# A change to a kernel

A Trainium2 kernel in raw Bass. Each change is traced through the code before it is run; then its result is given, and at the end why.

## The inputs

From the reference program:

~~~python
kernel_name = 'mk_seq_postln_d4_jaxref_r8_6b11e8'
~~~

The reference program's inputs, by name, type and shape:

~~~text
L0_attn_x: float32 [4, 512, 128]
L0_attn_time_decay: float32 [128, 1]
L0_attn_time_first: float32 [128, 1]
L0_attn_time_mix: float32 [1, 1, 128]
L0_attn_Wk: float32 [128, 128]
L0_attn_Wv: float32 [128, 128]
L0_attn_Wr: float32 [128, 128]
L0_attn_Wo: float32 [128, 128]
L0_ffn_W: float32 [8, 128, 128]
L0_ffn_b: float32 [8, 128]
L0_ffn_logits: float32 [8]
L0_ffn_u: float32 [8]
L1_attn_Wq: float32 [8, 8]
L1_attn_Wk: float32 [8, 8]
L1_attn_Wv: float32 [8, 8]
L1_attn_W_out: float32 [128, 128]
L1_attn_b_out: float32 [128]
L1_ffn_gate_w: float32 [8, 128]
L1_ffn_gate_b: float32 [8]
L1_ffn_w1: float32 [8, 128, 176]
L1_ffn_b1: float32 [8, 176]
L1_ffn_w3: float32 [8, 128, 176]
L1_ffn_b3: float32 [8, 176]
L1_ffn_w2: float32 [8, 176, 128]
L1_ffn_b2: float32 [8, 128]
L1_ffn_sw1: float32 [128, 176]
L1_ffn_sb1: float32 [176]
L1_ffn_sw3: float32 [128, 176]
L1_ffn_sb3: float32 [176]
L1_ffn_sw2: float32 [176, 128]
L1_ffn_sb2: float32 [128]
L2_attn_wq: float32 [128, 128]
L2_attn_wk: float32 [128, 128]
L2_attn_wv: float32 [128, 128]
L2_attn_wo: float32 [128, 128]
L2_ffn_ln1_w: float32 [128]
L2_ffn_ln2_w: float32 [128]
L2_ffn_wqkv: float32 [192, 128]
L2_ffn_wo: float32 [128, 128]
L2_ffn_gate_w: float32 [8, 128]
L2_ffn_w13: float32 [8, 512, 128]
L2_ffn_w2: float32 [8, 128, 256]
L3_attn_Wq: float32 [128, 128]
L3_attn_bq: float32 [128]
L3_attn_Wk: float32 [128, 32]
L3_attn_bk: float32 [32]
L3_attn_Wv: float32 [128, 32]
L3_attn_bv: float32 [32]
L3_attn_Wo: float32 [128, 128]
L3_attn_bo: float32 [128]
L3_attn_slopes: float32 [16]
L3_ffn_ln1_g: float32 [128]
L3_ffn_ln1_b: float32 [128]
L3_ffn_w1: float32 [512, 128]
L3_ffn_b1: float32 [512]
L3_ffn_ln2_g: float32 [512]
L3_ffn_ln2_b: float32 [512]
L3_ffn_w2: float32 [128, 512]
L3_ffn_b2: float32 [128]
~~~

## The kernel

This version passes the check below. Parts that the changes do not touch are left out, as marked.

~~~python
# ... lines 1 to 4 stand in the diff
F32 = mybir.dt.float32
BF16 = mybir.dt.bfloat16
ALU = mybir.AluOpType
ACT = mybir.ActivationFunctionType
AX_X = mybir.AxisListType.X
AX_XY = mybir.AxisListType.XY
P = 128
NB = 4
T = 512
NT = T // P
H = 16
HD = P // H
GH = 4
NG = H // GH
PARTS = 3
STACK = HD * PARTS * PARTS
ALIBI = 2 * PARTS
# ... lines 22 to 26 left out
FLT_MAX = 3.0e38
# ... lines 28 to 35 left out
LAYERS = [
    dict(phase=L1_ATTN, kv=H, scale=P ** -0.5, causal=False, rope=None, alibi=False),
    dict(phase=L2_ATTN, kv=H, scale=HD ** -0.5, causal=True, rope=0, alibi=False),
    dict(phase=L2_GQA, kv=NG, scale=HD ** -0.5, causal=True, rope=1, alibi=False),
    dict(phase=L3_ATTN, kv=NG, scale=1.0, causal=True, rope=None, alibi=True),
]
PREP_USES = [5 if c["rope"] is not None else 3 for c in LAYERS]
PREP_BASE = [sum(NB * n for n in PREP_USES[:i]) for i in range(4)]
# ... lines 44 to 46 left out
ST_ITEMS = [_CAUSAL if c["causal"] else _WHOLE for c in LAYERS]
S_ITEMS = [[(NT - 1 - t, js) for t, js in _CAUSAL] if c["causal"] else _WHOLE for c in LAYERS]
NI = [len(x) for x in S_ITEMS]
ITEM_BASE = [sum(NB * NG * n for n in NI[:i]) for i in range(4)]
S_ORDER = [[0, 1, 5] * 5 + [1] if n == 16 else ([0, 1, 5] * 4)[:n] for n in NI]
def s_back(L, i):
    order = S_ORDER[L] + S_ORDER[L][:i]
# ... lines 54 to 59 stand in the diff
    chain = next(c for c in CHAINS if L in c)
    at = chain.index(L)
    before = chain[at - 1] if at else None
    after = chain[at + 1] if at + 1 < len(chain) else None
    is_first, is_last = isinstance(b, int) and b == 0, isinstance(b, int) and b == NB - 1
    last_block = None if is_first and before is None else (before, NB - 1) if is_first else (L, b - 1)
    next_block = None if is_last and after is None else (after, 0) if is_last else (L, b + 1)
    prev = (L, b, g - 1) if g else last_block and (*last_block, NG - 1)
    follow = (L, b, g + 1) if g < NG - 1 else next_block and (*next_block, 0)
    ahead = (L, b, g + 2) if g < 2 else next_block and (*next_block, g - 2)
    return prev, follow, ahead, next_block if g == 0 else None, last_block
# ... lines 71 to 74 left out
FEEDS = {0: L1_MOE, 2: L2_MOE}
# ... lines 76 to 78 left out
def score_passes(L, b, g, i):
    ahead = neighbours(L, b, g)[2]
    if L and is_first(b) and g == 0 and any(L == c[0] for c in CHAINS):
        todo = [((L, 0, 1), k) for k in range(FIRST_S, NI[L])] + [(ahead, k) for k in range(NI[L])]
        twice = len(todo) - NI[L]
        return todo[2 * i:2 * i + 2] if i < twice else todo[twice + i:twice + i + 1]
    return [(ahead, i)] if ahead and i < NI[ahead[0]] else []
# ... lines 86 to 93 left out
EARLIER = dict(norm=(2, 1), stats2=(2, 1), norm2=(2, 3), xt=(2, 6), out=(2, 7))
# ... lines 95 to 107 left out
FFN_BANKS = [(0, 1, 5, 2)] + [(0, 1, 2, 3)] * (NB - 1)
TERNARY_ABS_AT, TERNARY_SUM_AT, TERNARY_AT, SLOPES_AT = (2, 0), (2, 1), (2, 8), (3, 12)
ROUTE = {
    0: dict(logits={(2, 1, 6): 0, (2, 3, 8): 1, (3, 2, 9): 2}, maxes={(2, 1, 8): 0, (2, 3, 9): 1, (3, 2, 10): 2},
# ... lines 112 to 118 left out
            scatter={(2, 2): [(0, 0, 4)], (2, 3): [(0, 4, 8)], (3, 0): [(1, 0, 4)], (3, 1): [(1, 4, 8)], (3, 3): [(2, 0, 8)]}),
    2: dict(logits={(2, 1, 6): 0, (2, 3, 8): 1, (3, 2, 9): 2}, maxes={}, exp={},
# ... lines 121 to 125 left out
            scatter={(2, 2): [(0, 0, 3)], (2, 3): [(0, 3, 6)], (3, 0): [(0, 6, 8), (1, 0, 2)], (3, 1): [(1, 2, 8)], (3, 3): [(2, 0, 8)]}),
# ... lines 127 to 135 left out
SUM_TILE = {L1_MOE: {38: (0, 0), 39: (0, 1), 50: (1, 0), 51: (1, 1)}, L2_MOE: {31: (0, 0), 32: (0, 1), 44: (1, 0), 45: (1, 1)}}
# ... lines 137 to 142 left out
GATHER_FIRST = {L1_MOE: (4, 8), L2_MOE: (2, 5)}
LEFT_S = {1: list(range(6, 11)), 3: list(range(11))}
SECOND_STATS_ITEM, SECOND_NORM_ITEM, SECOND_XT_ITEM = {3: {0: 0, 1: 1}}, {3: 5}, {3: 9}
START_ROUTED_SUM, START_ROUTED_STATS = {(1, 2): (2, 0), (1, 3): (2, 1), (3, 1): (3, 0), (3, 2): (3, 1)}, {(1, 4): 0, (1, 5): 1, (3, 3): 0, (3, 4): 1}
START_ROUTED_NORM, START_ROUTED_XT, START_ROUTED_OUT = {(1, 9): 2, (3, 8): 3}, {(2, 2): 2, (3, 9): 3}, {(2, 3): 2, (3, 10): 3}
UP_BANKS = (0, 1, 3)
GROUPS, GROUP_BLOCKS = 2, 2
# ... lines 150 to 164 left out
QUAD = [q for p in ROUTED for q in quads_of(p)]
ROUTED_NO = [sum(x[1] is not None for x in QUAD[:q]) for q in range(len(QUAD) + 1)]
# ... lines 167 to 170 left out
def is_routed(q):
    return QUAD[q][1] is not None
def group_no(q):
    return ROUTED.index(QUAD[q][0]) * GROUPS + QUAD[q][1]
def part_no(p, b):
    return ROUTED.index(p) * NB + b
# ... lines 177 to 187 left out
def rows_landed(rq):
    counts = [x[3] for x in QUAD if x[1] is not None]
# ... lines 190 to 199 left out
for _n, _w in [("decay", 1), ("first", 1), ("mix", 1), ("ln1_w", 1), ("ln2_w", 1), ("bq", 1), ("bk", 1),
# ... lines 201 to 220 left out
def end_at(L, b):
    return EARLIER if is_last(b) and any(L == c[-1] for c in CHAINS) else LATER
def at_least(eng, sem, count):
    if isinstance(count, int) and count <= 0:
        return
    eng.wait_ge(sem, count)
def build(nc, d):
    ctx = ExitStack()
    with ctx:
        def sb(name, shape, dt=F32):
            return ctx.enter_context(nc.sbuf_tensor(name, shape, dt))
        def sem(name):
            return ctx.enter_context(nc.semaphore(name))
        bank = [ctx.enter_context(nc.psum_tensor(f"bank{i}", [P, T], F32)) for i in range(8)]
# ... lines 235 to 238 left out
        XT = sb("XT", [P, NB * T])
        XTS = sb("XTS", [P, T])
        WC = sb("WC", [P, W_TOTAL])
        CC = sb("CC", [P, C_TOTAL])
        RC = sb("RC", [P, R_TOTAL])
        ident = sb("ident", [P, P])
# ... lines 245 to 250 stand in the diff
        picked = picked_buf[:, :].rearrange("p (t k e) -> p t k e", k=2, e=E)
        WSEL, BSEL = picked_buf[:, 0:P], picked_buf[:, P:2 * P]
        tables = sb("tables", [P, 2, 2, T])
        MW = sb("MW", [P, max(E * SLAB[L2_MOE], NGATE * SLAB[L1_MOE])])
        MW1 = MW[:, 0:16 * P]
        hidden_bias = sb("hidden_bias", [NGATE * BIAS_ROWS, BIAS_COLS])
# ... lines 257 to 275 left out
        PT = [sb(f"PT{i}", [P, GH, T]) for i in range(2)]
        M = [sb(f"M{i}", [P, NT * GH]) for i in range(2)]
        MR = sb("MR", [P, NT * GH])
        MS = [sb(f"MS{i}", [P, NT, PARTS, GH], BF16) for i in range(2)]
# ... lines 280 to 330 left out
        XST = [PT[0][:, i, :] for i in range(2)]
        AS = [PT[0][:, 2 + i // 2, i % 2 * HID2:(i % 2 + 1) * HID2] for i in range(3)]
        strips = PT[0][:, 2:4, :].rearrange("p a b -> p (a b)")
        GATED_HALF = [strips[:, i * HIDDEN[L1_MOE]:(i + 1) * HIDDEN[L1_MOE]] for i in range(5)]
        HH = [PT[1][:, i // 2, i % 2 * HID2:(i % 2 + 1) * HID2] for i in range(4)]
        HT = [PT[1][:, 2 + i, :] for i in range(2)]
        XM0, XM, KM, KE = (PT[0][:, i, :] for i in range(4))
        SG, KV, RWKV, KF1 = (PT[1][:, i, :] for i in range(4))
# ... lines 339 to 348 left out
        HG = [PT[0][:, :, :], MW1.rearrange("p (a b) -> p a b", a=NT)]
        HT2 = PT[1]
# ... lines 351 to 361 left out
        ld_c, ld_w0 = sem("load_first"), sem("load_l0_weights")
        ld_x, ld_0, ld_w, ld_1, ld_t, ld_m1, ld_m2, ld_f = (sem("load_" + n) for n in
                                                            ("x", "l0", "weights", "l1", "tables", "moe1", "moe2", "ffn"))
        pool_const = sem("pool_const")
        pool_passed, pe_passed, dve_passed = sem("pool_passed"), sem("pe_passed"), sem("dve_passed")
        y_ready, y_added, var_ready, rstd_ready, normed, x_saved, xt_ready, xt_evac, out_done = (sem(n) for n in (
            "pe_y", "dve_y_added", "dve_var", "pool_rstd", "dve_normed", "pool_x_saved", "pe_xt", "act_xt", "dma_out"))
        z_sem, z2_sem, sel_ready, xm0_ready, xm_ready, kvr_ready, km_ready, ke_ready, rwkv_ready = (sem(n) for n in (
            "act_z", "dve_z", "dve_sel", "pool_xm0", "dve_xm", "pe_kvr", "dve_km", "act_ke", "dve_rwkv"))
        c0a, c0b, sg_ready = sem("act_cols0"), sem("dve_cols0"), sem("act_sigmoid")
        kv_ready, kf_ready, wkv_ready, gated, pick_ready = (sem(n) for n in ("dve_kv", "pool_kf", "dve_wkv", "pool_gated", "dve_pick"))
        (late_xm, late_k, late_km, late_ke, late_r, late_sg, late_v, late_kv, late_scan, late_den, late_num, late_inv, late_rwkv,
         late_y, late_added, late_var, late_rstd, late_n, late_xt_ready, late_xt, late_x) = (sem(n) for n in (
             "pool_late_xm", "pe_late_k", "dve_late_km", "act_late_ke", "pe_late_r", "act_late_tanh", "pe_late_v", "dve_late_kv",
             "dve_late_scan", "pool_late_den", "pool_late_num", "dve_late_inv", "pool_late_rwkv", "pe_late_y", "dve_late_added",
             "dve_late_var", "pool_late_rstd", "act_late_n", "pe_late_xt", "act_late_xt", "pool_late_x"))
        (proj_ready, prep_evac, parts_ready, parts_stored, v_placed, s_ready, max_done, m_split, mt_ready, m_evac,
         st_ready, exp_done, pv_done, o_evac, ot_ready, o_normed, ao_ready, ao_evac, xts_ready, alibi_rows) = (sem(n) for n in (
             "pe_proj", "prep_evac", "pool_parts", "dma_parts", "pool_v", "pe_scores", "dve_max", "dve_shift",
             "pe_shift", "act_shift", "pe_scores_t", "act_exp", "pe_pv", "act_o", "pe_o_t", "dve_o", "pe_ao", "act_ao",
# ... lines 382 to 387 stand in the diff
        lg_ready, gm_ready, ge_ready = sem("pe_logits"), sem("dve_gmax"), sem("act_gexp")
        ld_b, hidden_split, zx_ready = sem("load_hidden_bias"), sem("pool_hidden_bias"), sem("dve_shared")
        zeroed = sem("dma_zeroed")
        (picks_ready, rank_ready, slots_ready, tiles_ready, gidx_ready) = (sem(n) for n in (
            "dve_picks", "pe_rank", "dve_slots", "dve_tiles", "dve_gather_idx"))
        scattered = [sem(f"dma_scattered{i}") for i in range(GROUPS)]
        xs_landed = [sem(f"dma_xs{i}") for i in range(2)]
        ys_stored = [sem(f"dma_ys{i}") for i in range(2)]
        gathered = [sem(f"dma_gathered{i}") for i in range(2)]
        (xs_t, xst_ready, up_ready, half_ready, hh_ready, ht_ready, hte_ready, down_done, ys_ready) = (sem(n) for n in (
            "pe_xs_t", "act_xst", "pe_slot_up", "slot_half_hidden", "slot_hidden", "pe_slot_ht", "act_slot_ht", "pe_slot_down", "act_ys"))
        bias_split = sem("pool_up_bias")
        (qs_ready, qm_ready, fu_ready, fg_ready, fv_ready, fr_ready, fn_ready, ft_ready, ft_evac) = (sem(n) for n in (
# ... lines 401 to 424 left out
        def prep_uses(L):
            return ["q", "qs", "k", "ks", "v"] if LAYERS[L]["rope"] is not None else ["q", "k", "v"]
        def U(L, b, g):
            return (b + NB * L) * NG + g
        def half(L, b, g):
            return (b + NB * L) * 2 + g // 2
        def item(L, b, g, i=0):
            return (b * NG + g) * NI[L] + (ITEM_BASE[L] + i)
        def sequence(L, unit):
            for b in range(NB):
                for g in range(NG):
# ... lines 436 to 441 left out
        def prep_bank(L, b, what):
            if isinstance(b, int) and b == 0 and starts_chain(L):
                return bank[3 + "qkv".index(what)] if L == 0 else bank[7]
# ... lines 445 to 453 left out
        def q_from(L, t):
            return t * P if LAYERS[L]["causal"] else 0
        def k_to(L, t):
            return (t + 1) * P if LAYERS[L]["causal"] else T
        def masked_by_reduce(L, t):
            return LAYERS[L]["causal"] and k_to(L, t) > T // 2
        def v_slot(L, g, j):
            return g * GH + (0 if LAYERS[L]["kv"] == NG else j)
        def v_at(g):
            return (HD + 1) * (g % 2)
        def kv_slot(L, g, j):
            return g if LAYERS[L]["kv"] == NG else g * GH + j
        @block.sync
        def _(sp):
# ... lines 468 to 485 left out
            def later_loads(n):
                if n == 0:
                    sp.wait_ge(pool_const, 2)
                if n < 8:
                    for a in range(4 * (n % 4), 4 * (n % 4) + 4):
                        sp.dma_start(slots_x[n // 4].rearrange("(p a r) c -> p a (r c)", p=P, r=NT)[:, a, :], zeros).then_inc(zeroed, 16)
                    sp.dma_start(tables[:, n // 4, n // 2 % 2, n % 2 * (T // 2):(n % 2 + 1) * (T // 2)],
                                 d["tables"][n // 4, n // 2 % 2, :, n % 2 * (T // 2):(n % 2 + 1) * (T // 2)]).then_inc(ld_t, 16)
                    if n == 0:
                        sp.dma_start(slope[:, :], d["slopes"]).then_inc(ld_f, 16)
                    if n == 1:
# ... lines 497 to 502 stand in the diff
                    sp.wait_ge(ld_m1, LD_M1)
                    for e in range(NGATE):
                        sp.dma_start(MW[i:i + 1, e * SLAB[L1_MOE] + BIAS_AT:(e + 1) * SLAB[L1_MOE]].bitcast(BF16).rearrange("o (a b) -> o a b", b=BIAS_COLS),
                                     bias_split3[e * BIAS_ROWS:(e + 1) * BIAS_ROWS, i, :]).then_inc(ld_m1, 16)
                elif n - 8 < 3:
                    for e in range(3 * (n - 8), 3 * (n - 8) + 3):
                        at = slice(e * SLAB[L1_MOE], (e + 1) * SLAB[L1_MOE])
                        sp.dma_start(MW[:, at], d["m1_w"][:, at]).then_inc(ld_m1, 16)
            def store_parts(L, b):
                B = b + NB * L
                nk = LAYERS[L]["kv"] * HD
                for g in range(NG):
# ... lines 515 to 524 left out
            def load_stack(L, b, g):
                if not (L == 0 and isinstance(b, int) and b == 0):
                    if isinstance(b, int) and b == 0:
                        sp.wait_ge(st_ready, item(L - 1, NB - 1, g, NI[L - 1]))
                    else:
                        sp.wait_ge(st_ready, item(L, b - 1, g, NI[L]))
# ... lines 531 to 542 left out
            def routed_sp(p):
                for q, (layer, group, at, n) in enumerate(QUAD):
                    if layer != p or not is_routed(q):
                        continue
                    rq = ROUTED_NO[q]
                    if at == 0:
                        sp.wait_ge(tiles_ready, group_no(q) + 1)
                        sp.wait_ge(scattered[group], 16 * 2 * GROUP_TILES * (ROUTED.index(p) + 1))
# ... lines 551 to 554 left out
            def attention_sp(L):
                if LAYERS[L]["alibi"]:
# ... lines 557 to 562 left out
                    sp.dma_start(KS[STACK:STACK + ALIBI, 0:NG, :], d["kpos"]).then_inc(alibi_rows, 16)
# ... lines 564 to 568 left out
                def unit(L, b, g):
                    prev, follow, ahead, prep, end = neighbours(L, b, g)
                    if g == 0:
                        load_stack(L, b, 3)
                    if follow:
                        load_shift(*follow)
                    if prep:
                        store_parts(*prep)
                        load_stack(*prep, 0)
                    elif g >= 2 and ahead:
                        load_stack(ahead[0], ahead[1], g - 1)
                    if L == 0:
                        later_loads(b * NG + g)
# ... lines 582 to 595 left out
        def _(pool):
            g = nc.gpsimd
            def wait(sem, count):
                at_least(pool, sem, count)
# ... lines 600 to 605 left out
            g.iota(rev[:, :], pattern=[[-1, E]], base=E, channel_multiplier=0, allow_small_or_imprecise_dtypes=True)
            g.iota(chan_w[:, :], pattern=[[0, 1]], base=E * P, channel_multiplier=1, allow_small_or_imprecise_dtypes=True)
            g.memset(zeros, 0.0)
            g.iota(expert_no[:, :], pattern=[[1, E]], base=0, channel_multiplier=0, allow_small_or_imprecise_dtypes=True)
            g.iota(region[:, :], pattern=[[REGION, E]], base=0, channel_multiplier=0, allow_small_or_imprecise_dtypes=True)
            g.iota(slot_no[:, :], pattern=[[1, SLOT_TILES]], base=0, channel_multiplier=0, allow_small_or_imprecise_dtypes=True)
# ... lines 612 to 625 left out
            for gg in range(NG):
# ... lines 627 to 631 left out
            def post_root(p, b):
                n0 = norm_index(p, b)
                rstd(n0)
                if p == L2_GQA:
                    g.tensor_copy(blk(X1, b), YB[:, :, :].rearrange("p a b -> p (a b)")).then_inc(x_saved, 1)
            def post_save(p, b):
                pi = post_index(p, b)
                n0 = norm_index(p, b)
                if p in (L2_GQA, LAST):
                    return
                wait(normed, pi + 1) if len(NORMS[p]) == 1 else wait(var_ready, n0 + 2)
                if p in NEXT_BIAS:
                    if p == L0_MIX:
                        wait(sel_ready, 32)
                    bias = NEXT_BIAS[p]()
                    g.tensor_tensor(tiles(blk(X, b)), N1[:, :, :], bias.rearrange("p (a b) -> p a b", a=1).to_broadcast([P, NT, P]),
                                    ALU.add).then_inc(x_saved, 1)
                else:
                    g.tensor_copy(blk(X, b), N1[:, :, :].rearrange("p a b -> p (a b)")).then_inc(x_saved, 1)
                if len(NORMS[p]) == 2:
                    rstd(n0 + 1)
            def post(p, b):
                post_root(p, b)
                post_save(p, b)
# ... lines 656 to 672 left out
            def layer0_pool():
# ... lines 674 to 679 left out
                post_root(L0_MIX, 0)
                bonus(1)
                post_save(L0_MIX, 0)
# ... lines 683 to 685 left out
                prep_pool(0, 0, lambda: post_root(L0_MIX, 1))
                post_save(L0_MIX, 1)
# ... lines 688 to 729 left out
            def prep_pool(L, b, between=None):
                B = b + NB * L
                c = LAYERS[L]
                rope = c["rope"] is not None
                base = b * PREP_USES[L] + PREP_BASE[L]
                nk = c["kv"] * HD
                for i, (f, parts, n) in enumerate(((QF, PQ, P), (KF, PK, nk))):
                    x = "qk"[i]
                    if rope:
                        wait(prep_evac, base + 2 * i + 2)
                        g.tensor_tensor(f[0:n, :], RA[0:n, i, :], RB[0:n, i, :], ALU.add).then_inc(rotated, 1)
                        pool.drain()
                    else:
                        wait(prep_evac, base + i + 1)
                    wait(cast_done, B * 4 + 1 + CASTS[rope].index(x + "0" if rope else x))
# ... lines 745 to 747 left out
                    wait(cast_done, B * 4 + 1 + CASTS[rope].index(x + "1"))
                    pool.drain()
                    g.tensor_tensor(parts[0:n, 2, :], RA[0:n, i, :], parts[0:n, 1, :], ALU.subtract).then_inc(parts_ready, 1)
            def place_v(L, b, gg):
                c = LAYERS[L]
                n = GH if c["kv"] == H else 1
                wait(prep_evac, (b + 1) * PREP_USES[L] + PREP_BASE[L])
                wait(pv_done, (U(L, b, gg) - 3) * NT)
                g.tensor_copy(VA[:, :, gg * GH:gg * GH + n, v_at(gg):v_at(gg) + HD],
                              VST[:, :, gg * n * HD:(gg + 1) * n * HD].rearrange("p t (h e) -> p t h e", e=HD)
                              ).then_inc(v_placed, 1)
            def shift(L, b, gg):
                m = M[gg % 2][:, :].rearrange("p (t j) -> p t j", j=GH)
                r = MR[:, :].rearrange("p (t j) -> p t j", j=GH)
                to = MS[gg % 2]
                wait(max_done, item(L, b, gg, NI[L]))
                wait(mt_ready, U(L, b, gg) - 1)
                g.tensor_copy(to[:, :, 0, :], m)
                pool.drain()
                g.tensor_tensor(r, m, to[:, :, 0, :], ALU.subtract)
                pool.drain()
# ... lines 769 to 774 stand in the diff
                for gg in range(3):
                    place_v(L, 0, gg)
            def attention_pool(L):
                p = LAYERS[L]["phase"]
                if starts_chain(L):
# ... lines 780 to 786 stand in the diff
                    if prep:
                        prep_pool(*prep)
                    if L == 0 and b == 2 and gg == 0:
                        split_hidden_bias()
                    if L == 0 and (b, gg) == (0, 1):
                        late_save(0, 0)
# ... lines 793 to 799 left out
                    if p - 1 in ROUTED and is_first(b) and gg in (1, 3):
                        post_root(p - 1, 2 + gg // 2)
                    if p - 1 in ROUTED and is_first(b) and gg == 2:
                        post_save(p - 1, 2)
                    if gg == 1 and end:
                        post_root(LAYERS[end[0]]["phase"], end[1])
                    if gg == 2 and end:
                        post_save(LAYERS[end[0]]["phase"], end[1])
                    if gg == 2 and ahead:
                        place_v(ahead[0], ahead[1], 0)
                        place_v(ahead[0], ahead[1], 1)
                    if gg == 3 and ahead:
                        place_v(ahead[0], ahead[1], 2)
# ... lines 813 to 823 left out
                    if ahead:
                        shift(*ahead)
                    if L in ROUTE:
                        for part, first, end in ROUTE[L]["scatter"].get((b, gg), ()):
                            scatter(FEEDS[L], part, range(first, end))
                    if p - 1 in ROUTED and is_first(b) and gg == 1:
                        gather(p - 1, 3)
                    if p - 1 in ROUTED and is_first(b) and gg == 3:
                        post_save(p - 1, 3)
# ... lines 833 to 860 left out
            def scatter(p, b, some=range(2 * NT)):
                group = b // GROUP_BLOCKS
                before = LAYERS[BEFORE[p]]["phase"]
                rows = XG if p == L2_MOE else tiles(X[:, :], NB * NT)
                pool.wait_ge(slots_ready, part_no(p, b) + 1)
                pool.wait_ge(zeroed, 16 * 16 * GROUPS)
                if p == L1_MOE:
                    pool.wait_ge(x_saved, post_index(before, b) + 1)
                for n in some:
                    at, k = b * NT + n // 2, n % 2
                    g.indirect_dma_start(slots_x[group], bass.IndirectOffsetOnAxis(ap=IDXS[:, at, k:k + 1], axis=0),
                                         rows[:, at, :], None).then_inc(scattered[group], 16)
            def gather(p, b, some=range(2 * NT)):
                group = b // GROUP_BLOCKS
                no = ROUTED.index(p) * GROUPS + group
# ... lines 876 to 886 left out
            def routed_pool(p):
                post_root(LAYERS[BEFORE[p]]["phase"], NB - 1)
                post_save(LAYERS[BEFORE[p]]["phase"], NB - 1)
                scatter(p, 3)
                if p == L1_MOE:
                    split_up_bias()
                first, then = GATHER_FIRST[p]
                gather(p, 0)
                gather(p, 1, range(first))
                post_root(p, 0)
                gather(p, 1, range(first, then))
# ... lines 898 to 900 left out
                post_save(p, 0)
                for gg in range(3):
                    place_v(AFTER[p], 0, gg)
                post_root(p, 1)
                post_save(p, 1)
                shift(AFTER[p], 0, 0)
# ... lines 907 to 919 left out
            post_root(L3_ATTN, NB - 1)
            post_save(L3_ATTN, NB - 1)
            ffn_root(1)
            for b in range(2, NB):
                post_root(LAST, b - 2)
                ffn_root(b)
            post_root(LAST, NB - 2)
            post_root(LAST, NB - 1)
        @block.scalar
        def _(act):
# ... lines 930 to 947 left out
            a.activation(cols0[:, 3:4], cc("first"), ACT.Exp).then_inc(c0a, 1)
# ... lines 949 to 972 left out
            def prep_act(L, b, what):
                c = LAYERS[L]
                B = b + NB * L
                base = b * PREP_USES[L] + PREP_BASE[L]
                nk = c["kv"] * HD
                rope = c["rope"] is not None
# ... lines 979 to 982 left out
                if what == "xts":
                    act.wait_ge(xt_evac, post_index(c["phase"] - 1, b) + 1)
                    at_least(act, proj_ready, base)
                    a.activation(XTS[:, :], blk(XT, b), ACT.Copy).then_inc(xts_ready, 1)
                elif what == "v":
                    if c["alibi"]:
                        return
                    act.wait_ge(proj_ready, base + PREP_USES[L])
                    at_least(act, v_placed, B * NG)
                    a.activation(VST[:, :, 0:nk], tiles(prep_bank(L, b, "v")[:, :])[:, :, 0:nk], ACT.Copy).then_inc(prep_evac, 1)
                elif what in ("q", "k"):
                    act.wait_ge(proj_ready, base + i + 1)
# ... lines 995 to 1017 left out
            def ao_out(L, b):
                B = b + NB * L
                act.wait_ge(ao_ready, B + 1)
                at_least(act, y_ready, post_index(LAYERS[L]["phase"], b))
                a.activation(AOT[:, :], bank[6][:, :], ACT.Copy).then_inc(ao_evac, 1)
            def attention_act(L):
                c = LAYERS[L]
                p = c["phase"]
# ... lines 1026 to 1030 left out
                def unit(L, b, g):
                    u = U(L, b, g)
                    prev, follow, ahead, prep, end = neighbours(L, b, g)
                    for i, (kt, js) in enumerate(ST_ITEMS[L]):
                        q0 = q_from(L, kt)
                        w = T - q0
                        act.wait_ge(st_ready, item(L, b, g, i) + 1)
                        at_least(act, pv_done, u * NT + kt - 1)
                        a.activation(PT[kt % 2][:, js[0]:js[-1] + 1, q0:T],
                                     tiles(bank[st_bank(L, g, i)][:, 0:w * len(js)], len(js)), ACT.Exp,
                                     scale=c["scale"]).then_inc(exp_done, 1)
                        if prep:
                            for what in places[LAYERS[prep[0]]["rope"] is not None].get(i, ()):
                                prep_act(*prep, what)
                        if prev and prev[2] % 2 and i == O_OUT_AT:
                            o_out(L, u - 1, g - 1)
                        if follow and i == shift_at(L, b, g) + 1:
                            m_out(*follow)
# ... lines 1049 to 1052 left out
                        if end and (g, i) == end_at(L, b)["out"]:
                            xt_out(LAYERS[end[0]]["phase"], end[1])
                        if L == 0 and (b, g, i) in LATE_ACT:
                            late_act(*LATE_ACT[b, g, i])
                        if L in ROUTE and (b, g, i) in ROUTE[L]["exp"]:
                            gate_exp(ROUTE[L]["exp"][b, g, i])
                sequence(L, unit)
                if ends_chain(L):
                    o_out(L, U(L, NB - 1, NG - 1), NG - 1)
# ... lines 1062 to 1183 left out
        def _(dve):
# ... lines 1185 to 1208 left out
            def post_sum(p, b, ks=(0, 1)):
# ... lines 1210 to 1212 left out
                elif p in ROUTED:
                    dve.wait_ge(gathered[b % 2], 16 * 2 * NT * (ROUTED.index(p) * GROUPS + b // 2 + 1))
# ... lines 1215 to 1366 left out
            def prep_dve(L, b, i):
                c = LAYERS[L]
                B = b + NB * L
                base = b * PREP_USES[L] + PREP_BASE[L]
                what = prep_uses(L)[i]
                nk = c["kv"] * HD
                if what == "v":
                    if c["alibi"]:
                        dve.wait_ge(proj_ready, base + i + 1)
# ... lines 1376 to 1378 left out
                elif c["rope"] is not None:
# ... lines 1380 to 1382 left out
                    dve.wait_ge(proj_ready, base + i + 1)
# ... lines 1384 to 1386 left out
            def reduce(L, b, g, i, early=False):
# ... lines 1388 to 1390 left out
                dve.wait_ge(s_ready, item(L, b, g, i) + 1)
# ... lines 1392 to 1413 left out
            def attention_dve(L):
# ... lines 1415 to 1428 left out
                def unit(L, b, g):
                    u = U(L, b, g)
                    prev, follow, ahead, prep, end = neighbours(L, b, g)
                    for i in range(NI[L]):
                        for unit_ahead, k in score_passes(L, b, g, i):
                            reduce(*unit_ahead, k)
                        if p - 1 in ROUTED and is_first(b):
                            if (g, i) in START_ROUTED_SUM:
                                part, k = START_ROUTED_SUM[g, i]
# ... lines 1438 to 1446 left out
                        if L in ROUTE:
# ... lines 1448 to 1450 left out
                            if (b, g, i) in at["picks"]:
                                part, step = at["picks"][b, g, i]
                                picks(FEEDS[L], part, [step])
                            if (b, g, i) in at["slots"]:
                                part, step = at["slots"][b, g, i]
# ... lines 1456 to 1493 left out
            def picks(p, b, steps):
                t = gate_tiles(b)
                first = p == L1_MOE
# ... lines 1497 to 1543 left out
            def slots(p, b, steps):
                first = b % GROUP_BLOCKS * NT
# ... lines 1546 to 1604 left out
            def routed_dve(p):
# ... lines 1606 to 1620 left out
                for k in PAIRS_OF[p]:
                    for j in range(PAIR_TILES[k]):
# ... lines 1623 to 1656 left out
                        if r in SUM_TILE[p]:
                            part, piece = SUM_TILE[p][r]
                            post_sum(p, part, (piece,))
# ... lines 1660 to 1665 left out
                        for i in FIRST_S_TILE[p].get(r, ()):
# ... lines 1667 to 1754 left out
        def _(pe):
            mm = nc.tensor.matmul
            tr = nc.tensor.transpose
            def xt(p, b, to):
# ... lines 1759 to 1764 left out
                for i in range(NT):
                    r = tr(to[:, i * P:(i + 1) * P], src[:, i, :], ident[:, :])
# ... lines 1767 to 1851 left out
            def prep_pe(L, b, i):
                c = LAYERS[L]
                B = b + NB * L
                base = b * PREP_USES[L] + PREP_BASE[L]
                what = prep_uses(L)[i]
                if prep_bank(L, b, what) in bank[6:]:
                    at_least(pe, prep_evac, base + i)
                if i == 0:
                    if prep_bank(L, b, what) is bank[7]:
                        pe.wait_ge(xt_evac, post_index(c["phase"] - 1, 0) + 1)
                    elif c["phase"] - 1 in ROUTED and b == 1:
                        pe.wait_ge(xt_evac, post_index(c["phase"] - 1, 1) + 1)
# ... lines 1864 to 1872 left out
                    else:
                        pe.wait_ge(xt_evac, post_index(c["phase"], b) - 2)
                w = attn_weights(L)[("q", "qs", "k", "ks", "v").index(what)]
# ... lines 1876 to 1887 left out
            def score(L, b, g, i, early=False):
                t, js = S_ITEMS[L][i]
                to = bank[7 - i % 2 * 2] if early else bank[S_ORDER[L][i]]
                causal = LAYERS[L]["causal"]
# ... lines 1892 to 1896 left out
                if not early:
                    at_least(pe, max_done, item(L, b, g, i) + 1 - s_back(L, i))
                elif i > 1:
                    pe.wait_ge(max_done, item(L, b, g, i) - 1)
                elif i:
                    pe.wait_ge(xst_ready, (ROUTED.index(LAYERS[L]["phase"] - 1) + 1) * GROUPS * GROUP_QUADS)
                else:
                    pe.wait_ge(prep_evac, PREP_BASE[L] + PREP_USES[L])
                for n, j in enumerate(js):
                    s = to[:, n * kl:(n + 1) * kl]
                    by_pe = causal and not masked_by_reduce(L, t)
                    r = mm(s, QS[0:ROWS_SHIFT, g * GH + j, t * P:(t + 1) * P], KS[0:ROWS_SHIFT, kv_slot(L, g, j), 0:kl],
                           start=True, stop=not by_pe)
                    if by_pe:
                        r = mm(s[:, kl - P:kl], identb[:, :], maskb[:, :], start=False, stop=True)
# ... lines 1912 to 1918 stand in the diff
                at_least(pe, exp_done, item(L, b, g, i) - 1)
                for n, j in enumerate(js):
                    s = bank[st_bank(L, g, i)][:, n * w:(n + 1) * w]
                    r = mm(s, KS[:, kv_slot(L, g, j), kt * P:(kt + 1) * P], QS[:, g * GH + j, T - w:T], start=True, stop=not causal)
                    if causal:
                        r = mm(s[:, 0:P], maskb[:, :], identb[:, :], start=False, stop=True)
                r.then_inc(st_ready, 1)
            def values(L, b, g, kt):
                u = U(L, b, g)
                q0 = q_from(L, kt)
                if kt == 0:
# ... lines 1930 to 1936 stand in the diff
                r.then_inc(pv_done, 1)
            def shift_t(L, b, g):
                w = U(L, b, g)
                pe.wait_ge(m_split, w + 1)
                at_least(pe, o_normed, (b + NB * L) * 2 + (g - 2) // 2 + 1)
                to = bank[7][0:PARTS * GH, 0:T // 2].bitcast(BF16)
                for t in range(NT):
                    r = tr(to[:, t * P:(t + 1) * P], MS[g % 2][:, t, :, :].rearrange("p a b -> p (a b)"), identb[:, :])
# ... lines 1945 to 1953 left out
            def ao_t(L, b, preps):
                pe.wait_ge(o_normed, half(L, b, NG - 1) + 2)
                at_least(pe, prep_evac, preps)
                if L in FEEDS and b == 2:
                    pe.wait_ge(slots_ready, part_no(FEEDS[L], 1) + 1)
# ... lines 1959 to 1961 left out
            def ffn_up_tile(b, i):
                to = bank[FFN_BANKS[b][i]]
                mm(to[:, :], blk(XT, b)[:, i * P:(i + 1) * P], FW1[:, :], start=True, stop=False)
                mm(to[:, :], pick_parts[:, :], up_bias[:, :], start=False, stop=True).then_inc(fu_ready, 1)
            def attention_pe(L):
                c = LAYERS[L]
                p = c["phase"]
                if starts_chain(L):
# ... lines 1970 to 1974 left out
                    for i in LEFT_S.get(L, ()):
                        score(L, 0, 0, i, True)
                        if i == SECOND_XT_ITEM.get(L):
# ... lines 1978 to 1984 left out
                    for g in range(0 if L else 2):
                        for i in range(NI[L]):
# ... lines 1987 to 1990 left out
                def unit(L, b, g):
                    u = U(L, b, g)
                    prev, follow, ahead, prep, end = neighbours(L, b, g)
                    for i in range(NI[L]):
# ... lines 1995 to 1997 left out
                        if prep:
                            at = PE_PREP[LAYERS[prep[0]]["rope"] is not None]
                            if i in at:
                                prep_pe(*prep, at[i])
                        if prev and i == 1:
                            values(*prev, NT - 1)
                        for kt in range(NT - 1):
                            if i == min(kt_end(L, kt) + 1, NI[L] - 1):
                                values(L, b, g, kt)
                        if follow and i == shift_at(L, b, g):
                            if L == 0:
                                late_freed(b, g)
                            shift_t(*follow)
# ... lines 2011 to 2013 left out
                        if prev and prev[2] % 2 and i == O_T_AT:
                            o_t(*prev, u + 2 if follow else u + 1, not follow)
                        if L == 0 and (b, g, i) in LATE_PE:
                            late_pe(*LATE_PE[b, g, i])
                        if end and g == 0 and i == AO_T_AT:
                            ao_t(*end, PREP_BASE[prep[0]] + (prep[1] + 1) * PREP_USES[prep[0]] if prep else PREP_BASE[L] + NB * PREP_USES[L])
                        if end and (g, i) == Y_AT:
                            pe.wait_ge(ao_evac, end[1] + NB * end[0] + 1)
                            y_out(AOT, attn_weights(end[0])[5], end[1], LAYERS[end[0]]["phase"])
                        if end and (g, i) == end_at(L, b)["xt"]:
                            if L in FEEDS and b > 1:
                                pe.wait_ge(slots_ready, part_no(FEEDS[L], b - 2) + 1)
                            xt(LAYERS[end[0]]["phase"], end[1], bank[6])
                        if L == 3 and is_last(b) and (g, i) == TERNARY_SUM_AT:
                            pe.wait_ge(qs_ready, 1)
                            pe.wait_ge(max_done, ITEM_BASE[L] + NB * NG * NI[L])
# ... lines 2030 to 2036 left out
                        if L in ROUTE:
                            at = ROUTE[L]
                            if (b, g, i) in at["logits"]:
                                if at["logits"][b, g, i] == 0:
                                    pe.wait_ge(y_added, post_index(p, 1) + 1)
                                logits(FEEDS[L], at["logits"][b, g, i])
                            if (b, g, i) in at["rank"]:
                                rank(FEEDS[L], at["rank"][b, g, i])
                sequence(L, unit)
                if ends_chain(L):
                    values(L, NB - 1, NG - 1, NT - 1)
                    o_t(L, NB - 1, NG - 1, U(L, NB - 1, NG - 1) + 1, True)
            def last_ao(L):
                ao_t(L, NB - 1, NB * PREP_USES[L] + PREP_BASE[L])
            def last_y(L):
                pe.wait_ge(ao_evac, NB * L + NB)
                y_out(AOT, attn_weights(L)[5], NB - 1, LAYERS[L]["phase"])
            def scored(L):
                pe.wait_ge(exp_done, ITEM_BASE[L] + NB * NG * NI[L])
                pe.wait_ge(max_done, ITEM_BASE[L] + NB * NG * NI[L])
# ... lines 2057 to 2062 left out
            def rank(p, b):
                group, first = b // GROUP_BLOCKS, b % GROUP_BLOCKS * NT
                end = first + NT
                to = bank[6]
                pe.wait_ge(picks_ready, part_no(p, b) + 1)
                chosen = GA[:, group * GROUP_TILES:(group + 1) * GROUP_TILES, :]
                mm(to[:, first * E:end * E], before_tri[:, :], chosen[:, first:end, :].rearrange("p a b -> p (a b)"),
                   start=True, stop=False, skip_group_check=True)
                for t in range(end):
                    at, stop = max(first, t + 1), end + int(end == GROUP_TILES)
                    if stop > at:
                        r = mm(to[:, at * E:stop * E].rearrange("p (a b) -> p a b", b=E), ones_bf[:, :],
# ... lines 2075 to 2081 left out
            def routed_pe(p):
# ... lines 2083 to 2098 left out
                def up(n):
                    q, i = tile_of(n)
                    _, group, first, _ = QUAD[q]
                    to = bank[UP_BANKS[n % 3]]
                    if group is None:
                        rows = blk(XT, first)[:, i * P:(i + 1) * P]
                        w = MW[:, E * SLAB[p]:E * SLAB[p] + 2 * h]
                        bias = MW[:, E * SLAB[p] + BIAS_AT:(E + 1) * SLAB[p]].bitcast(BF16) if p == L1_MOE else None
                        if i == 0:
                            pe.wait_ge(xt_evac, post_index(p - 1, first) + 1)
                    else:
                        at = first + i
# ... lines 2111 to 2118 left out
                    if p == L1_MOE:
                        at_least(pe, half_ready, n - 2)
                        mm(to[:, 0:2 * h], rows, w, start=True, stop=False)
                        mm(to[:, 0:2 * h], ones_bf[:, :], bias, start=False, stop=True).then_inc(up_ready, 1)
                    else:
                        at_least(pe, hh_ready, n - 2)
                        mm(to[:, 0:2 * h], rows, w, start=True, stop=True).then_inc(up_ready, 1)
# ... lines 2126 to 2149 left out
                for k in PAIRS_OF[p]:
                    if run_at(k) == 0:
                        slots_t(k // 2)
                    for j in range(PAIR_TILES[k]):
# ... lines 2154 to 2160 left out
                        if r == LAST_XT_TILE[p]:
                            xt(LAYERS[L]["phase"], NB - 1, bank[7])
# ... lines 2163 to 2170 left out
                        for i in FIRST_S_TILE[p].get(r, ()):
# ... lines 2172 to 2227 left out
def _rotary(interleaved):
    freqs = np.float32(1.0) / np.float32(10000.0) ** (np.arange(0, HD, 2, dtype=np.float32) / np.float32(HD))
    angle = np.arange(T, dtype=np.float32)[None, :] * freqs[:, None].astype(np.float32)
    ch = np.arange(P) % HD
    f = ch // 2 if interleaved else ch % (HD // 2)
    sign = np.where((ch % 2 == 0) if interleaved else (ch < HD // 2), -1.0, 1.0).astype(np.float32)
    return np.stack([np.cos(angle)[f], np.sin(angle)[f] * sign[:, None]]).astype(np.float32)
def _swap(n, interleaved):
    ch = np.arange(n)
    return ch ^ 1 if interleaved else ch ^ (HD // 2)
def kernel(**inputs):
    import ml_dtypes
    import concourse.bacc as bacc
    from concourse.bass_utils import run_bass_kernel_spmd
    a = {k: np.asarray(x) for k, x in inputs.items()}
    c = np.ascontiguousarray
    bf = ml_dtypes.bfloat16
    arrays = {}
    x = a["L0_attn_x"]
    arrays["L0_attn_x"] = c(x)
    arrays["xT"] = c(x.reshape(NB * T, P).T)
# ... lines 2249 to 2257 left out
    arrays["wpack"] = c(np.concatenate([w[n] for n in W_COLS], axis=1))
    def col(v):
        out = np.zeros((-(-v.size // P) * P,), np.float32)
        out[:v.size] = v.reshape(-1)
        return out.reshape(-1, P).T
    cols = {"decay": a["L0_attn_time_decay"], "first": a["L0_attn_time_first"], "mix": a["L0_attn_time_mix"],
# ... lines 2264 to 2266 left out
    arrays["cols"] = c(np.concatenate([col(cols[n]) for n in C_COLS], axis=1))
    rows = {"logits": a["L0_ffn_logits"], "u": a["L0_ffn_u"], "gate_b": a["L1_ffn_gate_b"],
            "b_out": a["L1_attn_b_out"], "bv": a["L3_attn_bv"], "bo": a["L3_attn_bo"], "f_b1": a["L3_ffn_b1"], "f_b2": a["L3_ffn_b2"]}
    arrays["rows"] = c(np.concatenate([rows[n].reshape(-1) for n in R_COLS]))
    arrays["L0_ffn_W"] = c(a["L0_ffn_W"].reshape(E * P, P))
    arrays["L0_ffn_b"] = c(a["L0_ffn_b"])
    for n, k in (("l1_wq", "L1_attn_Wq"), ("l1_wk", "L1_attn_Wk"), ("l1_wv", "L1_attn_Wv")):
        arrays[n] = c(a[k].T)
# ... lines 2275 to 2280 stand in the diff
    def experts(name):
        return np.concatenate([a["L1_ffn_" + name], a["L1_ffn_s" + name][None]])
    low = np.zeros((NGATE, P, P), np.float32)
    low[:, :f1 - P] = experts("w2")[:, P:]
    low[:, f1 - P] = experts("b2")
    room = np.zeros((P, f1), np.float32)
    arrays["m1_w"] = c(np.concatenate([np.concatenate([experts("w1")[e], experts("w3")[e], experts("w2")[e, :P], low[e], room], axis=1)
                                       for e in range(NGATE)], axis=1))
    arrays["m1_b"] = c(np.concatenate([experts("b1"), experts("b3")], axis=1).reshape(NGATE * BIAS_ROWS, BIAS_COLS))
    w13 = a["L2_ffn_w13"]
    f2 = w13.shape[1] // 2
    slabs = [np.concatenate([w13[e].T, *a["L2_ffn_w2"][e].T.reshape(f2 // P, P, P)], axis=1) for e in range(E)]
    arrays["m2_w"] = c(np.concatenate(slabs, axis=1))
    arrays["f_w1"] = c(a["L3_ffn_w1"].T)
    arrays["f_w2"] = c(a["L3_ffn_w2"].T.reshape(4, P, P).transpose(1, 0, 2))
    arrays["slopes"] = c(a["L3_attn_slopes"].reshape(H, 1))
    pad = np.zeros((P - STACK, H, T))
    arrays["qpad"] = pad.astype(bf)
    pad[ROWS_SHIFT - STACK:] = 1.0
    arrays["kpad"] = pad.astype(bf)
    pos = np.arange(T)
    kp = np.stack([pos // 256 * 256, pos % 256]).astype(bf)
    arrays["kpos"] = c(np.broadcast_to(np.tile(kp, (PARTS, 1))[:, None, :], (ALIBI, NG, T)))
    nc = bacc.Bacc("TRN2", target_bir_lowering=False, num_devices=1, dynamic_dma_scratch_size=4096)
    d = {n: nc.dram_tensor("in_" + n, v.shape, mybir.dt.from_np(v.dtype), kind="ExternalInput").ap() for n, v in arrays.items()}
    d["out"] = nc.dram_tensor("out_x", (NB, T, P), F32, kind="ExternalOutput").ap()
    build(nc, d)
    r = run_bass_kernel_spmd(nc, [{"in_" + n: v for n, v in arrays.items()}], core_ids=[0])
    return r.results[0]["out_x"]
~~~

## The check

Each version is built for the chip and then run in the instruction-level simulator with its race detector on. The run must end, and the outputs must be finite and agree with the reference within bounds. A version can fail by a data race, a semaphore race, a deadlock, NaN or inf, wrong values, a read of memory that it has not written, or a refusal by the build. The simulator fills memory that was never written with NaN and refuses most reads of bytes that still belong to an earlier tile. The race detector takes semaphore waits and drains, with what follows from them, as order. Queue order serves between TensorE's matmuls and transposes, except in the row-tile case below; on another engine it does not order a compute instruction's write after an earlier compute instruction's read, whatever the distance. It also counts as data races, when nothing orders them, two engines on one PSUM bank and 32-partition quadrant, reads included; two matmuls from different row tiles of one tiling mode into one bank and quadrant; and two Pool instructions in which different Q7 cores both read or both write the same 16 partitions, the cores being counted from each operand's start partition. A wait on an engine's compute instruction covers its earlier compute instructions. Most reads of SBUF or PSUM bytes last written under another tensor's name are refused, padding included.

## Change 1, to the kernel above

~~~diff
--- before.py
+++ after.py
@@ -1,4 +1,5 @@
 from contextlib import ExitStack
+from itertools import islice
 import numpy as np
 import concourse.bass as bass
 from concourse import mybir
@@ -54,6 +55,12 @@
     return NI[L] + i - max(k for k in range(len(order)) if order[k] == S_ORDER[L][i])
 def st_bank(L, g, i):
     return 2 + (g * NI[L] + i) % 2
+DIAGONAL_AT = {1: (0, 0, 2), 3: (0, 2, 4), 5: (1, 0, 2), 7: (1, 2, 4), 8: (2, 0, 2), 9: (2, 2, 4), 10: (3, 0, 4)}
+DIAGONALS = [2, 4, 6, 7]
+CUT_BY_PE = [(2, 3, 1), (2, 3, 3)]
+def cut_by_pool(L, b, g):
+    return LAYERS[L]["causal"] and g > 0 and not (b == 0 and L in (1, 3)) and (L, b, g) not in CUT_BY_PE
+CUT_UNITS = [(L, b, g) for L in range(4) for b in range(NB) for g in range(NG) if cut_by_pool(L, b, g)]
 def kt_end(L, kt):
     return max(i for i, (t, _) in enumerate(ST_ITEMS[L]) if t == kt) + 1
 def neighbours(L, b, g):
@@ -245,6 +252,7 @@
         identb = sb("identb", [P, P], BF16)
         maskw = sb("maskw", [P, T], BF16)
         maskb = maskw[:, T - P:T]
+        keep = sb("keep", [P, P])
         masked_scores = {k: sb(f"masked_scores{k}", [P, T], BF16) for k in (0, 1, 5)}
         WQKV1 = sb("WQKV1", [P, 3, P])
         picked_buf = sb("picked", [P, 2 * P])
@@ -382,6 +390,7 @@
              "pool_xts", "dma_alibi"))
         qm_used, tern_ready = sem("dve_absum_used"), sem("dve_ternary")
         slope_ready = sem("dve_slope")
+        ld_keep, cut_done = sem("load_keep"), sem("pool_cut")
         rotated, rest_ready, cast_done = sem("pool_rotated"), sem("pool_rest"), sem("act_cast")
         stack_landed = [sem(f"dma_stack{g}") for g in range(NG)]
         shift_landed = [sem(f"dma_shift{i}") for i in range(2)]
@@ -497,6 +506,8 @@
                         sp.dma_start(FW1[:, :], d["f_w1"]).then_inc(ld_f, 16)
                     if n == 2:
                         sp.dma_start(FW2[:, :, :], d["f_w2"]).then_inc(ld_f, 16)
+                    if n == 3:
+                        sp.dma_start(keep[:, :], d["keep"]).then_inc(ld_keep, 16)
                 elif 12 <= n < 12 + PARTS:
                     i = n - 12
                     sp.wait_ge(hidden_split, 1)
@@ -769,6 +780,11 @@
                 g.tensor_copy(to[:, :, 1, :], r)
                 pool.drain()
                 g.tensor_tensor(to[:, :, 2, :], r, to[:, :, 1, :], ALU.subtract).then_inc(m_split, 1)
+            def cut(L, b, gg, i):
+                kt, first, end = DIAGONAL_AT[i]
+                p = PT[kt % 2][:, first:end, kt * P:(kt + 1) * P]
+                pool.wait_ge(exp_done, item(L, b, gg, i) + 1)
+                g.affine_select(p, p, [[0, end - first], [1, P]], ALU.is_ge, 0.0, base=0, channel_multiplier=-1).then_inc(cut_done, 1)
             def start_pool(L):
                 if L:
                     prep_pool(L, 0)
@@ -780,7 +796,34 @@
                     if L == 0:
                         shift(L, 0, 0)
                     shift(L, 0, 1)
+                def cut_unit(L, b, gg):
+                    prev, follow, ahead, prep, end = neighbours(L, b, gg)
+                    save_at = 2 if end_at(L, b) is EARLIER else 10
+                    pieces = iter([(FEEDS[L], part, n) for part, first, to in ROUTE[L]["scatter"].get((b, gg), ()) for n in range(first, to)]
+                                  if L in ROUTE else [])
+                    for i in range(NI[L]):
+                        if i in DIAGONAL_AT:
+                            cut(L, b, gg, i)
+                        if gg == 2 and ahead and i == 0:
+                            place_v(ahead[0], ahead[1], 0)
+                            place_v(ahead[0], ahead[1], 1)
+                        if gg == 3 and ahead and i == 4:
+                            place_v(ahead[0], ahead[1], 2)
+                        if gg == 1 and end and i == 10:
+                            post_root(LAYERS[end[0]]["phase"], end[1])
+                        if gg == 2 and end and i == save_at:
+                            post_save(LAYERS[end[0]]["phase"], end[1])
+                        if i in (2, 4, 6):
+                            for layer, part, n in islice(pieces, 1):
+                                scatter(layer, part, [n])
+                    if ahead:
+                        shift(*ahead)
                 def unit(L, b, gg):
+                    if cut_by_pool(L, b, gg):
+                        if (L, b, gg) == CUT_UNITS[0]:
+                            pool.wait_ge(ld_keep, 16)
+                        cut_unit(L, b, gg)
+                        return
                     prev, follow, ahead, prep, end = neighbours(L, b, gg)
                     if gg == 0:
                         place_v(L, b, 3)
@@ -1912,7 +1955,7 @@
                 r.then_inc(s_ready, 1)
             def score_t(L, b, g, i):
                 kt, js = ST_ITEMS[L][i]
-                causal = LAYERS[L]["causal"]
+                causal = LAYERS[L]["causal"] and not cut_by_pool(L, b, g)
                 w = T - q_from(L, kt)
                 if i == 0:
                     pe.wait_ge(shift_landed[g % 2], (half(L, b, g) + 1) * 48)
@@ -1930,7 +1973,10 @@
                     if g % 2 == 0:
                         at_least(pe, o_evac, half(L, b, g))
                     pe.wait_ge(v_placed, u + 1)
-                pe.wait_ge(exp_done, item(L, b, g, kt_end(L, kt)))
+                if cut_by_pool(L, b, g):
+                    pe.wait_ge(cut_done, CUT_UNITS.index((L, b, g)) * DIAGONALS[-1] + DIAGONALS[kt])
+                else:
+                    pe.wait_ge(exp_done, item(L, b, g, kt_end(L, kt)))
                 for j in range(GH):
                     r = mm(bank[4][32 * j:32 * (j + 1), q0:T], VA[:, kt, v_slot(L, g, j), :], PT[kt % 2][:, j, q0:T],
                            start=(kt == 0 and g % 2 == 0), stop=(kt == NT - 1 and g % 2 == 1), skip_group_check=True)
@@ -2275,6 +2321,7 @@
     arrays["ident"] = np.eye(P, dtype=np.float32)
     arrays["identb"] = np.eye(P).astype(bf)
     triangle = np.where(np.arange(P)[None, :] > np.arange(P)[:, None], MASKED, 0.0)
+    arrays["keep"] = np.where(np.arange(P)[None, :] >= np.arange(P)[:, None], np.float32(FLT_MAX), np.float32(0.0)).astype(np.float32)
     arrays["maskw"] = np.concatenate([np.zeros((P, T - P)), triangle], axis=1).astype(bf)
     arrays["tables"] = c(np.stack([_rotary(True), _rotary(False)]))
     f1 = a["L1_ffn_w1"].shape[2]
~~~

### Trace

1. The hunks, in order.
- Import of `islice`.
- `DIAGONAL_AT`, `DIAGONALS`, `CUT_BY_PE`, `cut_by_pool`, `CUT_UNITS`: constants that choose the units masked by Pool.
- New SBUF tensor `keep` [128, 128] fp32, 512 bytes per partition.
- New semaphores `ld_keep`, `cut_done`.
- `later_loads(3)` loads `keep` and adds 16 to `ld_keep`.
- `cut`: an in-place Pool `affine_select` on the diagonal block of `PT[kt % 2]`, after `exp_done`, incrementing `cut_done`.
- `cut_unit` replaces the Pool `unit` body for cut units and reorders `place_v`, `post_root`, `post_save`, `scatter`, `shift`.
- `score_t` drops the mask matmul for cut units.
- `values` waits on `cut_done` instead of `exp_done` for cut units.
- Host array `keep`.

2. Which units are cut? Layers 1, 2, 3 are causal. Layer 1: b = 1..3, g = 1..3, 9 units. Layer 2: 12 units less (2,3,1) and (2,3,3), 10 units. Layer 3: 9 units. `CUT_UNITS[0]` is (1,1,1). It waits for `ld_keep` 16, posted by the load in layer 0 at n = 3, long before. No instruction reads `keep`. The space total cannot be formed from the printed lines.

3. Do the `cut_done` counts cover the exps? `_CAUSAL` is left out. `LEFT_S` uses `range(11)`, so NI is 11, and `DIAGONAL_AT` implies kt 0 at items 0-3, kt 1 at 4-7, kt 2 at 8-9, kt 3 at 10. Item 10 holds 4 heads × 128 columns = 512; items 8 and 9 hold 2 × 256. Each unit has 7 cuts, at items 1, 3, 5, 7, 8, 9, 10.
- `values` kt 0 waits base+2: the cut at item 3, which waited `exp_done` item+4 = `kt_end` 4.
- kt 1 waits base+4: item 7, `kt_end` 8.
- kt 2 waits base+6: item 9, `kt_end` 10.
- kt 3 waits base+7: item 10, `kt_end` 11.
For (1,1,1) the base is 0, and for the last unit, index 27, it is 189, reaching 196. Each count equals the old `exp_done` wait by transitivity, so the read by TensorE stays ordered after the exps.

4. Is `PT` rewritten under a cut? Exp waits `pv_done, u * NT + kt - 1`, which is values of kt-2 on the same buffer, and that followed its cuts. For kt 0 of the next unit this is values kt 2 of the previous unit; for kt 1 it is values kt 3. Consecutive cuts touch disjoint heads or the other buffer. Input and output both start at partition 0, so each Q7 core keeps its own 16 partitions. `PT` is SBUF, which Pool can reach. The `pv_done` wait closes this hazard.

5. Is the select right? The index is column − partition ≥ 0, with partition the key and column the query within the block: query ≥ key is kept, the rest is filled with 0.0. The old `mm(s[:, 0:P], maskb, identb)` added maskb transposed, masked where key > query. The two agree on the diagonal.

6. Are all scatters still issued? `cut_unit` issues one piece at each of i = 2, 4, 6, three per unit at most, and leaves the rest of `pieces` unconsumed. Layer 2's table: (2,2) has 3 pieces, (2,3) has 3, (3,0) is g = 0 and uncut, (3,1) and (3,3) are in `CUT_BY_PE`. Layer 0 is never cut. Nothing is dropped, so `scattered` reaches its totals.

7. Can the new Pool order close a cycle? Pool's earlier work is now interleaved with waits on exps of the current unit.
- `place_v(ahead, 0/1)` at gg 2, i 0 waits `pv_done` (u+2−3)·4 and u·4. The latter is values kt 3 of unit u−1, issued by TensorE at i = 1 and needing only the previous unit's cuts.
- `place_v(ahead, 2)` at gg 3, i 4 waits (u+3−3)·4, the same kind of count.
- Scatter at (2,2,2) needs `slots_ready` 5 for part 0; the `slots` schedule is left out. TensorE itself waits on part 0 in unit (2,3), and the logits run at (2,1,6).
- `post_root` at gg 1, i 10 comes after cut 10, and `shift(*ahead)` follows it. `LATER` and the body of `rstd` are left out. With `EARLIER` norm at (2,1), `post_root` precedes it in Pool's order.
- `post_save` at gg 2: in layer 3 `var_ready` comes from DVE at (2,1) under `EARLIER`, saved at i = 2. DVE's progress in unit u needs scores of unit u+2 up to that item, which TensorE issues before values kt 0 at i = 5.
- `shift_t(*follow)` in unit u needs `m_split` from Pool's unit u−1, which ends after cut 10 of u−1, itself dependent on TensorE's score_t item 10 of u−1.
The printed lines show no cycle. Lines 793-799 and 813-823 of the old `unit`, skipped for cut units, are left out.

8. What does Exp now receive? The exp of `PT[...][:, js, q0:T]` covers the diagonal block. The row shift comes from `score`, which keeps its mask (`by_pe`, or `masked_by_reduce`), so the max is taken over keys ≤ query only. Before the change, entries with key > query carried `MASKED` and gave 0. Now they give exp(scale·(s − m)) with s unbounded by m. fp32 overflows when the exponent passes about 88.7.

9. How large can that exponent be? Layers 1 and 2 use scale `HD ** -0.5` = 0.354 on post-norm activations with head size 8; 88 would need a raw gap of 250, which is unlikely. Layer 3 has `scale=1.0` and `alibi=True`. `kpos` puts the absolute key position into rows of `KS`, which `score_t` reads in full, so each score holds slope × key position. For a future key the term grows by slope × (key − query), up to 127 × slope inside the block. Overflow needs a slope above about 0.70, less once the q·k difference adds in. The slopes come from `L3_attn_slopes`, whose values are not printed. The geometric ALiBi series for H = 16 begins at 2^(−1/2) = 0.707, and 127 × 0.707 = 89.8, above 88.7. The pairs at distance 126 give 89.1. For query 0 of the kt 0 block the max is its single own score. Layer 3's cut units are g = 1..3, heads 4-15, however; head 0 lies in g = 0, which `cut_by_pool` excludes.

10. Step 9's figure therefore applies to an uncut group. In that series head 4 has slope 2^(−2.5) = 0.177, and 127 × 0.177 = 22.5, leaving 66 for the q·k gap. If instead the slopes are drawn at random with unit size, overflow follows in some head. The exclusion of g = 0 also follows from Pool's `prep_pool` and `place_v(L, b, 3)` work there. If inf did arise, it would stand in `PT` until the cut overwrote it with 0.0, before `values` reads, so it would appear only on the way.

11. Weighing. Counts, the select direction, the scatter totals and the `PT` reuse all close on printed lines. No fault is certain. The possible ones, in order: an inf out of the unmasked Exp in layer 3, depending on unprinted slopes and weights; a cycle through the unprinted `slots` and `LATER` schedules; a build refusal for 512 more bytes. The riskiest new access is the in-place `affine_select` on `PT`, closed by its `exp_done` wait, by the `cut_done` wait in `values` and by `at_least(act, pv_done, u * NT + kt - 1)`. The forecast is a pass, with moderate confidence.

Verdict before the run: it passes the check (chance of passing: 58 in 100).

### Result

The version produced NaN or inf.

~~~text
NonfiniteError: dt.float32@bank3_set:[[512, 128], [1, 512]]_acted has 1209 nonfinite elements, 1.84478759765625%
~~~

## Trying a fix

Steps 8 and 9 found it: Exp reads unmasked future keys. `bank3` is an `st_bank`; its `_acted` output over [128, 512] holds 1209 nonfinite elements, 1.8448 % of 65536. Likely layer 3, with `scale=1.0` and unprinted slopes. Its units need the mask before Exp.

~~~diff
--- before.py
+++ after.py
@@ -60,5 +60,5 @@
 CUT_BY_PE = [(2, 3, 1), (2, 3, 3)]
 def cut_by_pool(L, b, g):
-    return LAYERS[L]["causal"] and g > 0 and not (b == 0 and L in (1, 3)) and (L, b, g) not in CUT_BY_PE
+    return LAYERS[L]["causal"] and not LAYERS[L]["alibi"] and g > 0 and not (b == 0 and L == 1) and (L, b, g) not in CUT_BY_PE
 CUT_UNITS = [(L, b, g) for L in range(4) for b in range(NB) for g in range(NG) if cut_by_pool(L, b, g)]
 def kt_end(L, kt):
~~~

Layer 3 returns to the TensorE mask, the `exp_done` wait and the old Pool order, all from one predicate. `CUT_UNITS` shrinks to 19 units and `cut_done` ends at 133; its indices stay consistent. The 19 units of layers 1 and 2 keep the cut. The main risk is that the overflow came from one of those layers, whose scale is 0.354; a Pool order fault hidden until now is the second. Chance of passing: 66 in 100.

The patched version passed the check.

The run bears out layer 3 as the source: with its nine units out of the cut, no inf appears; the patched version was not run on a chip. The patch cures the overflow there by masking before Exp, and gives up 9 of the 28 cut units. It puts no bound on layers 1 and 2, whose Exp stays unmasked. `keep`, its load and the `ld_keep` wait still serve no reader and could go.

## Why change 1 failed

The check fails a nonfinite `_acted` result, here that of Exp, even when it is overwritten later; the rule comes from the check and the message. Before the change the `maskb` matmul in `score_t` pushed the key > query scores down before Exp, so the row max bounded what was left. By the code the 0.0 fill of `cut` replaces the infs before `values` reads `PT`, so likely only the checker objects; on a chip, not run.

The trace in hindsight. Steps 8 and 9 found the mechanism; step 10 played it down, though it added that slopes of unit size would overflow. It wrote "head 4 has slope 2^(−2.5) = 0.177, and 127 × 0.177 = 22.5", assuming a geometric series. The printed line `arrays["slopes"] = c(a["L3_attn_slopes"].reshape(H, 1))` shows that the slopes are an input, so no printed line bounds slope × distance or the q·k gap at `scale=1.0`. Step 11 ranked the suspicion first yet forecast a pass. Step 10's "only on the way" is no relief, since the check fails NaN or inf in Exp's result here. Step 9's "unlikely" for layers 1 and 2 agrees with the patched version. The counts of steps 2, 3 and 6 hold for the failing version. The cycle of step 7 did not appear in the patched version, which keeps `cut_unit` for layers 1 and 2; for layer 3 no run that reached its end tested it.

To carry over. When a causal mask moves from before Exp to after it, bound the unmasked scores against the masked row max for every layer affected, using its scale and any position bias. If the bound rests on input values that are not known, inf in the intermediate stays possible, and a pass shows only that the inputs of that run do not reach it.
